# A change to a kernel

A Trainium2 kernel in Tile. Each change is traced through the code before it is run; then its result is given, and at the end why.

## The inputs

From the reference program:

~~~python
kernel_name = 'mk_gnn_resnorm_d1_gnn_r8_3df9fb'
_drawn_inputs = setup_inputs
def setup_inputs(seed: int=0):
    np.random.seed(seed)
    _w = jnp.asarray
    def _rec_inputs():
        import jax
        import jax.numpy as jnp
        _gk = jax.random.key(seed)
        x = -0.0006008 + 1.001 * jax.random.normal(jax.random.fold_in(_gk, 1), (6250, 128), jnp.float32)
        src = jax.random.randint(jax.random.fold_in(_gk, 2), (100000,), 0, 6250, jnp.int32)
        dst = jax.random.randint(jax.random.fold_in(_gk, 3), (100000,), 0, 6250, jnp.int32)
        _o = jnp.argsort(dst, stable=True)
        src = src[_o]
        dst = dst[_o]
        edge_attr_128 = 0.000167468 + 1.0002 * jax.random.normal(jax.random.fold_in(_gk, 11), (100000, 128), jnp.float32)
        return (x, src, dst, edge_attr_128)
    x, src, dst, edge_attr_128 = _rec_inputs()
    def _L0_gnn_setup():
        import jax, jax.numpy as jnp
        import numpy as np
        N_NODES = 2500
        N_EDGES = 40000
        D = 128
        LN_EPS = 1e-05
        key = jax.random.key(seed)
        k1, k2, k3, k4 = jax.random.split(key, 4)
        x = jax.random.normal(k1, (N_NODES, D), dtype=jnp.float32)
        edge_index = jax.random.randint(k2, (2, N_EDGES), 0, N_NODES, dtype=jnp.int64)
        edge_attr = jax.random.normal(k3, (N_EDGES, D), dtype=jnp.float32)
        W = jax.random.normal(k4, (3 * D, D), dtype=jnp.float32) / np.sqrt(3 * D)
        b = jnp.zeros((D,), dtype=jnp.float32)
        gamma = jnp.ones((D,), dtype=jnp.float32)
        beta = jnp.zeros((D,), dtype=jnp.float32)
        return {'x': x, 'edge_index': edge_index, 'edge_attr': edge_attr, 'W': W, 'b': b, 'gamma': gamma, 'beta': beta}
    _L0_gnn_all = _L0_gnn_setup()
    _L0_gnn_in = {k: v for k, v in _L0_gnn_all.items() if k in ('W', 'b', 'gamma', 'beta')}
    del _L0_gnn_all
    return {'x': x, 'src': src, 'dst': dst, 'edge_attr_128': edge_attr_128, 'L0_gnn_W': _L0_gnn_in['W'], 'L0_gnn_b': _L0_gnn_in['b'], 'L0_gnn_gamma': _L0_gnn_in['gamma'], 'L0_gnn_beta': _L0_gnn_in['beta']}
def setup_inputs(seed=0):
    import zlib
    import numpy as np
    out = dict(_drawn_inputs(seed))
    spreads = {'L0_gnn_b': (0.0, 0.1), 'L0_gnn_gamma': (1.0, 0.2), 'L0_gnn_beta': (0.0, 0.1)}
    factors = {}
    for name, (base, spread) in spreads.items():
        noise = np.random.default_rng([zlib.crc32(name.encode()), seed]).standard_normal(out[name].shape)
        drawn = base * np.exp(spread * noise) if base else spread * noise
        out[name] = jnp.asarray(drawn.astype(out[name].dtype))
    for name, factor in factors.items():
        out[name] = (out[name] * factor).astype(out[name].dtype)
    return out
~~~

## The kernel

This version passes the check below. Parts that the changes do not touch are left out, as marked.

~~~python
from contextlib import ExitStack
import concourse.bass as bass
import concourse.tile as tile
from concourse import mybir
from concourse._compat import with_exitstack
from concourse.masks import make_identity
F32 = mybir.dt.float32
BF16 = mybir.dt.bfloat16
F16 = mybir.dt.float16
I32 = mybir.dt.int32
AF = mybir.ActivationFunctionType
ALU = mybir.AluOpType
AX = mybir.AxisListType
P = 128
D = 128
LN_EPS = 1e-5
N = 6250
E = 100000
TILES = 782
LAST = E - (TILES - 1) * P
NB, BN = 50, 125
RUN = 8
NPAD = 6400
PT = 4
WN = 42
TABLES = [(0, 512), (0, 1536), (0, NPAD)]
PIECES = 196
TABLE_FROM = [0, 13, 45, PIECES]
HALF = PIECES // 2
BANKS = {"hp": 2, "sel": 3, "tr": 1}
# ... lines 31 to 40 stand in the diff
FN = 4
PG = 7
PG_AT = 192
XG = 4
ROW = 132
ACW = 130
MAGIC = 12582912.0
BIG = 1.0e4
TINY = 1.0e-12
def first_tiles():
    out = [0]
    for n, _, _, _ in SPLITS:
# ... lines 53 to 58 stand in the diff
    return t.unsqueeze(2).to_broadcast([t.shape[0], t.shape[1], n])
def row_bc(t, n):
    return t.unsqueeze(1).to_broadcast([t.shape[0], n, t.shape[1]])
def flat(t):
    return t.rearrange("p t d -> p (t d)")
def fast_path(ctx, tc, io, bad_d, found):
    nc = tc.nc
    first_tile = first_tiles()
    const = ctx.enter_context(tc.tile_pool(name="const", bufs=1))
    dram = ctx.enter_context(tc.tile_pool(name="dram", bufs=1, space=bass.MemoryType.DRAM))
    psum = ctx.enter_context(tc.tile_pool(name="psum", bufs=1, space=bass.MemoryType.PSUM))
    xb_d = [dram.tile([3, hi - lo, D], BF16, name=f"xb_d{k}") for k, (lo, hi) in enumerate(TABLES)]
    written = mybir.DependencyInfo(mybir.DependencyClass.Sync, mybir.DependencyReason.DATA)
    done = []
    def pe(i, cost=1):
# ... lines 74 to 81 stand in the diff
    early = ExitStack()
    setup = early.enter_context(tc.tile_pool(name="setup", bufs=1))
    proj_pool = early.enter_context(tc.tile_pool(name="proj", bufs=2))
    xT_of = {}
    def load_x(g, k):
        xT = proj_pool.tile([P, XG * P], F32, name="xT", bufs=3)
        n = min(XG * P, (NPAD, TABLES[1][1])[k] - g * XG * P)
        nc.sync.dma_start(xT[:, :n], io[("xT", "xN")[k]][:, g * XG * P:g * XG * P + n])
        xT_of[g, k] = xT
    n0 = SPLITS[0][3][0]
    b_bc = const.tile([P, D], F32, name="b_bc")
    gamma_bc = const.tile([P, D], F32, name="gamma_bc")
    beta_bc = const.tile([P, D], F32, name="beta_bc")
    w3 = const.tile([P, 3, D], F32, name="w3")
    w_in = io["W"].rearrange("(k p) d -> p k d", p=P)
    src_i = setup.tile([P, TILES], I32, name="src_i")
    dst_i = setup.tile([HALF, 2, PT * P], I32, name="dst_i")
    base_i = setup.tile([1, PIECES], I32, name="base_i")
    dst0_i = setup.tile([1, BY_PE, PT * P], I32, name="dst0_i")
    DG = 2
    held = {}
    def edge_feats(q):
        t0 = q * PT
        g = min(DG, PIECES - q)
        eT = edge.tile([P, DG * PT * P], F32, name="eT", bufs=3)
        for n in ([(0, g)] if q else [(i, 1) for i in range(g)]):
            c0, c1 = n[0] * PT * P, min((n[0] + n[1]) * PT * P, (TILES - t0) * P)
# ... lines 109 to 118 left out
    nc.scalar.dma_start(gamma_r, dram_ap(io["gamma"], 0, [[D, 1], [1, D]]))
    nc.sync.dma_start(src_i[:, :n0], io["srcT"][:, :n0])
    nc.scalar.dma_start(dst0_i, dram_ap(io["dstC"], 0, [[BY_PE * PT * P, 1], [PT * P, BY_PE],
# ... lines 122 to 133 left out
    def late_loads():
        nc.scalar.dma_start(w3[:, 0, :], w_in[:, 0, :])
        for t, v in ((b_bc, io["b"]), (beta_bc, io["beta"]), (gamma_bc, io["gamma"])):
            nc.scalar.dma_start(t, dram_ap(v, 0, [[0, P], [1, D]]))
# ... lines 138 to 148 left out
    beside_t = psum.tile([P, 512], F32, name="beside")
    beside, counts = beside_t[:, :PG_AT], beside_t[:, PG_AT:]
    iota_p, zero_p, at = beside[:, 0:P], beside[:, P:P + 1], beside[:, P + 8:P + 8 + NB]
    part = const.tile([P, 1], F32, name="part")
    before = const.tile([P, P], BF16, name="before")
# ... lines 154 to 157 left out
    minus_h = const.tile([P, P], BF16, name="minus_h")
    spare = const.tile([P, TMAX], F32, name="spare")
    part_w = const.tile([P, 1], F32, name="part_w")
    over_w = const.tile([P, 2], F32, name="over_w")
    def constants():
        nc.vector.tensor_copy(iota_p, iota_i)
        nc.vector.tensor_copy(iota_row, iota_i)
        nc.vector.tensor_copy(part, part_i)
        nc.vector.memset(zero_p, 0.0)
        nc.vector.tensor_scalar(over_w[:, 0:1], part, WN - 0.5, float(WN), op0=ALU.is_gt,
                                op1=ALU.mult)
        nc.vector.tensor_scalar(over_w[:, 1:2], part, 2 * WN - 0.5, float(WN), op0=ALU.is_gt,
                                op1=ALU.mult)
        nc.vector.tensor_scalar(before, iota_row, part, None, op0=ALU.is_gt)
        nc.vector.tensor_tensor(part_w, part, over_w[:, 0:1], op=ALU.subtract)
        nc.vector.tensor_tensor(part_w, part_w, over_w[:, 1:2], op=ALU.subtract)
        nc.vector.tensor_copy(ident_h, ident)
        nc.vector.tensor_scalar(minus_h, ident, -1.0, None, op0=ALU.mult)
    def more_constants():
        nc.vector.tensor_copy(ident_f16, ident)
        nc.vector.tensor_scalar(minus_f16, ident, -1.0, None, op0=ALU.mult)
        nc.vector.tensor_scalar(twice_f16, ident, 2.0, None, op0=ALU.mult)
    empty = const.tile([P, RUN, ROW], F32, name="empty")
    none = const.tile([P, 2], F32, name="none")
    nc.vector.memset(none[:, 0:1], 0.0)
    nc.vector.memset(none[:, 1:2], 200.0)
    def clean():
# ... lines 185 to 195 stand in the diff
    wmean = const.tile([P, 4], F32, name="wmean")
    w = const.tile([P, 3, D], F32, name="w")
    bias = const.tile([P, D], F32, name="bias")
    sgn_r = const.tile([1, D], BF16, name="sgn_r")
    def signs():
        nc.vector.tensor_scalar(gamma_r, gamma_r, 0.0, 2.0, op0=ALU.is_ge, op1=ALU.mult)
        nc.vector.tensor_scalar(sgn_r, gamma_r, -1.0, None, op0=ALU.add)
        spread = psum.tile([P, 512], F32, name="pa")[:, :D]
        nc.tensor.matmul(spread, ones_h[0:1, :], sgn_r, start=True, stop=True)
        nc.scalar.copy(sgn, spread)
    def weights(j0, j1):
        nc.vector.tensor_reduce(wsum[:, j0:j1], w3[:, j0:j1, :], axis=AX.X, op=ALU.add)
        nc.vector.tensor_scalar(wmean[:, j0:j1], wsum[:, j0:j1], 1.0 / D, None, op0=ALU.mult)
        for j in range(j0, j1):
            nc.vector.scalar_tensor_tensor(w[:, j, :], w3[:, j, :], wmean[:, j:j + 1], sgn,
                                           op0=ALU.subtract, op1=ALU.mult)
    def biases():
        nc.vector.tensor_reduce(wsum[:, 3:4], b_bc.unsqueeze(1), axis=AX.X, op=ALU.add)
        nc.vector.tensor_scalar(wmean[:, 3:4], wsum[:, 3:4], 1.0 / D, None, op0=ALU.mult)
        nc.vector.scalar_tensor_tensor(bias, b_bc, wmean[:, 3:4], sgn, op0=ALU.subtract,
                                       op1=ALU.mult)
    bkt = const.tile([P, TILES], F32, name="bkt")
    bkt_h = const.tile([P, TILES], BF16, name="bkt_h")
    sloc = const.tile([P, TILES], F32, name="sloc")
    src_f = setup.tile([P, TILES], F32, name="src_f")
    def source_blocks(t0, t1, part=None):
        c = slice(t0, t1)
# ... lines 223 to 234 left out
    def source_places(t0, t1, c):
# ... lines 236 to 238 left out
        for s, (_, k, _, _) in enumerate(SPLITS):
# ... lines 240 to 244 left out
        if t1 == TILES:
            for p0 in range(LAST, P, 32):
                nc.vector.memset(bkt_h[p0:p0 + 32, TILES - 1:TILES], 99.0)
# ... lines 248 to 262 left out
    def windows():
        nc.scalar.copy(flat(dst_f), flat(dst_i))
# ... lines 265 to 268 left out
        nc.gpsimd.dma_start(drel_d.rearrange("(p h) e -> p (h e)", h=2), flat(drel))
# ... lines 270 to 297 left out
    xa = tabs.tile([P, NB, 3 * D], BF16, name="xa")
    acc = tabs.tile([P, NB, ACW], F32, name="acc")
    n_proj = [-(-NB // XG), TABLES[1][1] // (XG * P)]
    n_banks = 0
    def store_part(xb_t, i):
        nc.sync.dma_start(dram_ap(xb_d[0], i * TABLES[0][1] * D, [[XG * D, P], [1, XG * D]]),
                          flat(xb_t[:, i]))
    def project(g, k):
# ... lines 306 to 309 left out
        name = ("sel", "sel", "tr", "sel")[n_banks % 4]
        n_banks += 1
        ps = psum.tile([P, XG, P], F32, name=name, bufs=BANKS[name])
        for j in range(m):
            nc.tensor.matmul(ps[:, j, :], xT[:, j * P:(j + 1) * P], w[:, min(k, 1), :],
                             start=j == 0, stop=j == m - 1, skip_group_check=True)
        yield
        full = ps[:, :m, :]
        if k == 0:
            o = [xa[:, t0:t0 + m, i * D:(i + 1) * D] for i in range(3)]
# ... lines 320 to 324 left out
        for i in range(2):
# ... lines 326 to 329 left out
            nc.tensor.matmul(full, minus_h, o[i], start=False, stop=True, skip_group_check=True)
            yield
        if g == 0 and k == 1:
# ... lines 333 to 335 left out
            nc.sync.dma_start(
                dram_ap(xb_d[1], 0, [[XG * D, P], [TABLES[1][1] * D, 3], [1, XG * D]]),
# ... lines 338 to 341 left out
        if k == 1:
            n0 = g * XG * P
            for (lo, hi), t in zip(TABLES[:2], xb_d):
                if lo <= n0 < hi:
                    nc.sync.dma_start(
                        dram_ap(t, (n0 - lo) * D, [[XG * D, P], [(hi - lo) * D, 3], [1, XG * D]]),
                        xb_t.rearrange("p i t d -> p i (t d)"))
        if k == 2:
            nc.sync.dma_start(
                dram_ap(xb_d[2], t0 * D, [[NB * D, P], [NPAD * D, 3], [1, m * D]]),
                xb_t[:, :, :m, :].rearrange("p i t d -> p i (t d)"))
        yield
    room = [const.tile([P, NB], F32, name=f"room{s}") for s in range(len(SPLITS))]
# ... lines 355 to 357 left out
    def places(s, t0, T):
        cap = SPLITS[s][1] * P
# ... lines 360 to 365 left out
        early = t0 < SPLITS[0][3][0] + SPLITS[0][3][1]
        parts = [(0, NB)] if early else [(0, NB // 2), (NB // 2, NB)]
        for b0, b1 in parts:
            nc.vector.tensor_tensor(oh_v[:, b0:b1, :], row_bc(bkt_h[:, t0:t0 + T], b1 - b0),
                                    col_bc(iota_p[:, b0:b1], T), op=ALU.is_equal)
            yield
        for b0, b1 in parts:
            nc.vector.tensor_tensor_scan(flat(sc_v[:, b0:b1, :]), flat(oh_v[:, b0:b1, :]),
                                         zero_p.to_broadcast([P, (b1 - b0) * T]),
                                         sc_v[:, b0 - 1, T - 1:T] if b0 else 0.0,
# ... lines 376 to 387 left out
        nc.vector.tensor_tensor(at, room[s], ps[:, 0:NB], op=ALU.add)
        nc.vector.tensor_tensor(room[s], room[s], ps[:, NB:2 * NB], op=ALU.add)
        nc.vector.tensor_tensor(at, at, end[:, :NB], op=ALU.subtract)
        for b0, b1 in parts:
            nc.vector.tensor_tensor(far_v[:, b0:b1, :], oh_v[:, b0:b1, :],
                                    col_bc(at[:, b0:b1], T), op=ALU.mult)
            if not early:
                nc.scalar.activation(flat(sc_v[:, b0:b1, :]), flat(sc_v[:, b0:b1, :]), AF.Square)
# ... lines 396 to 404 left out
        else:
# ... lines 406 to 411 left out
            for k, (wt, v, back) in enumerate(terms):
                for b in range(0, NB, PG):
# ... lines 414 to 417 left out
                    nc.tensor.matmul(sums[:, skip:c1 - c0], wt, row,
                                     start=(k == 0 and b == 0),
                                     stop=(k == len(terms) - 1 and b + PG >= NB),
                                     skip_group_check=True)
# ... lines 422 to 441 left out
    def check_early():
        n = place_pool.tile([P, NB], F32, name="n_edges")
        nc.vector.tensor_scalar(n, room[0], SPLITS[0][2] - 0.5, None, op0=ALU.is_gt)
        nc.vector.tensor_reduce(bad[:, 4:5], n.unsqueeze(1), axis=AX.X, op=ALU.max)
    def check_room(s):
        for s, r in [(s, room[s])]:
            _, k, f, _ = SPLITS[s]
# ... lines 449 to 465 left out
    HS, HG = 9, 3
    hs_of = [const.tile([P, HG * PT, ROW], F32, name=f"hs{i}") for i in range(HS // HG)]
    for h in hs_of:
        nc.gpsimd.memset(h[:, :, D:ROW], 0.0)
# ... lines 470 to 475 left out
    def edge_loads(q):
# ... lines 477 to 483 left out
        if q >= BY_PE:
            c1 = g * PT * P
            nc.sync.dma_start(
                db[:, :c1], dram_ap(drel_d, t0 * P, [[0, P], [1, c1]]))
# ... lines 488 to 499 left out
    def edge_hot(q):
# ... lines 501 to 505 left out
        if q < BY_PE:
            db = psum.tile([P, PT * P], F32, name="sel", bufs=BANKS["sel"])
# ... lines 508 to 511 left out
    def edges(s, q):
# ... lines 513 to 517 left out
        hp = psum.tile([P, PT, P], F32, name="hp", bufs=2)
        for j in range(m):
            at = slice(j * P, (j + 1) * P)
            pe(nc.tensor.matmul(hp[:, j, :], eT[:, at], w[:, 2, :], start=j == 0, stop=False,
                                skip_group_check=True), 4)
        for j in range(m):
            at = slice(j * P, (j + 1) * P)
            pe(nc.tensor.matmul(hp[:, j, :], oh[:3 * WN, at], win[:3 * WN, :],
                                start=False, stop=j == m - 1, skip_group_check=True))
        held["hp", q] = hp
    def evict(s, q):
        t0 = q * PT
        m = min(PT, TILES - t0)
        hs, hp = hs_all[q % HS], held.pop(("hp", q))
        if q % HG == 0:
            fill(q, HG)
        nc.scalar.copy(hs[:, :m, 0:D], hp[:, :m, :])
# ... lines 535 to 537 left out
    def scatters(n, tied):
        total, seen, at = sum(c for _, c in done), 0, []
        for i, c in done:
            seen += c
            while len(at) < n and seen * n >= (len(at) + 1) * total:
                at.append(i)
        done.clear()
        for k, (s, q, j) in enumerate(waiting[:n]):
            t = q * PT + j
            parts = P if t < TILES - 1 else LAST
            i = nc.gpsimd.indirect_dma_start(
                out=sorted_d[s][:, :],
                out_offset=bass.IndirectOffsetOnAxis(ap=place_i[:parts, t:t + 1], axis=0),
                in_=hs_all[q % HS][:parts, j, :], in_offset=None,
            )
            if tied:
                tc.add_manual_dep(i.ins, at[k].name, written, reason="rows behind products")
            tc.declare_no_dep(i.ins, group=f"scatter{s}", reason="rows of different edges")
            tc.add_to_no_dep_group(f"scatter{s}", i.ins)
            if q < EARLY:
                tc.declare_no_dep(i.ins, group="clear", reason="see check_early")
                tc.add_to_no_dep_group("early", i.ins)
        del waiting[:n]
    late = {}
    def open_late():
        early.close()
        late["blk"] = ctx.enter_context(tc.tile_pool(name="blk", bufs=2))
        late["fin"] = ctx.enter_context(tc.tile_pool(name="fin", bufs=2))
        late["turn"] = 0
        late["msg"] = [late["blk"].tile([P, KMAX, ACW], F32, name=f"msg{i}", bufs=1)
                       for i in range(MS)]
        for m in late["msg"]:
            nc.vector.memset(m[:, :, D:ACW], 1.0)
# ... lines 571 to 577 stand in the diff
    beta2 = const.tile([P, D], F32, name="beta2")
    rg = const.tile([P, D], F32, name="rg")
    def cuts():
        t = beta2
        nc.vector.tensor_tensor(g2, gamma_bc, sgn, op=ALU.mult)
        nc.vector.tensor_scalar(t, g2, 1.0e-30, None, op0=ALU.max)
        nc.vector.reciprocal(rg, t)
        nc.vector.tensor_tensor(t, rg, beta_bc, op=ALU.mult)
        nc.vector.tensor_scalar(t, t, -1.0, BIG, op0=ALU.mult, op1=ALU.min)
        nc.vector.tensor_scalar(cut, t, -BIG, None, op0=ALU.max)
        nc.vector.tensor_scalar(t, t, BIG, None, op0=ALU.is_ge)
        nc.vector.scalar_tensor_tensor(t, g2, TINY, t, op0=ALU.is_lt, op1=ALU.max)
        nc.vector.tensor_reduce(bad[:, 5:6], t.unsqueeze(1), axis=AX.X, op=ALU.max)
    AB = 4
    n_xs = -(-NB // AB)
    def acc_load(i):
        b0, m = i * AB, min(AB, NB - i * AB)
        nc.sync.dma_start(acc[:, b0:b0 + m, 0:D],
                          io["xblk"][:, b0 * D:(b0 + m) * D].rearrange("p (b d) -> p b d", d=D))
    def acc_scale(i0, i1):
        if i0 == 0:
            nc.vector.memset(acc[:, :, D:ACW], 0.0)
            late["rg"] = psum.tile([P, PT, P], F32, name="sel", bufs=BANKS["sel"])[:, 0, :]
            nc.vector.tensor_copy(late["rg"], rg)
        for i in range(i0, i1):
            b0, m = i * AB, min(AB, NB - i * AB)
# ... lines 604 to 627 stand in the diff
            self.ohe = blk.tile([P, KMAX, P], F32, name="ohe", bufs=4)
            nc.vector.tensor_tensor(self.ohe[:, :k, :],
                                    self.hl[:, :k, D:D + 1].to_broadcast([P, k, P]),
                                    row_bc(iota_p, k), op=ALU.is_equal)
        def turn(self):
            self.ohn = late["blk"].tile([P, KMAX, P], BF16, name="ohn", bufs=2)
            half = self.ohe.bitcast(BF16)
            for j0, m in [(0, self.k)]:
                tr = psum.tile([P, PT, P], F32, name="tr", bufs=BANKS["tr"]).bitcast(BF16)
                tr = tr.rearrange("p t (h d) -> p (t h) d", h=2)
                for j in range(m):
                    pe(nc.tensor.transpose(tr[:, j, :], half[:, j0 + j, 1::2], ident_h))
                self.tr = tr
        def turned(self):
            nc.scalar.copy(self.ohn[:, :self.k, :], self.tr[:, :self.k, :])
        def seed(self, g):
            j0, m = self.groups[g]
            self.sel[g] = psum.tile([P, PT, P], F32, name="sel", bufs=BANKS["sel"])
            nc.scalar.copy(self.sel[g][:, :m, :], self.hl[:, j0:j0 + m, 0:D])
        def pick(self, g):
            j0, m = self.groups[g]
            if g in self.sel:
                sel = self.sel[g]
            else:
                name = "hp" if (g + self.p * len(self.groups)) % 2 else "sel"
                sel = psum.tile([P, PT, P], F32, name=name, bufs=BANKS[name])
                nc.tensor.matmul(sel[:, :m, :], ident, self.hl[:, j0:j0 + m, 0:D], start=True,
# ... lines 655 to 665 stand in the diff
            sq = blk.tile([P, PT, P], F32, name="sq")
            for j in range(m):
                nc.scalar.activation(sq[:, j, :], self.sel[g][:, j, :], AF.Square,
                                     accum_out=ss[:, j:j + 1])
            std = blk.tile([P, PT], F32, name="std", bufs=4)
            nc.scalar.activation(std[:, :m], ss[:, :m], AF.Sqrt, bias=eps, scale=1.0 / D)
            self.std[g] = std
        def root(self, g):
            m = self.groups[g][1]
            self.rstd[g] = late["blk"].tile([P, PT], F32, name="rstd", bufs=4)
            nc.vector.reciprocal(self.rstd[g][:, :m], self.std[g][:, :m])
        def scale(self, g):
            j0, m = self.groups[g]
            rstd = self.rstd[g]
            for j in range(m):
                nc.vector.scalar_tensor_tensor(self.msg[:, j0 + j, 0:D], self.sel[g][:, j, :],
                                               rstd[:, j:j + 1], cut, op0=ALU.mult, op1=ALU.max)
        def sums(self, i=0):
            k = self.kp
# ... lines 685 to 694 stand in the diff
                                    op=ALU.add)
    beta_p = counts[:, 0:D]
    def beta_row():
        nc.vector.tensor_copy(beta_p, beta_bc)
# ... lines 699 to 714 stand in the diff
            nc.vector.tensor_tensor(self.ohe[:, :k, :],
                                    self.hl[:, :k, D:D + 1].to_broadcast([P, k, P]),
                                    row_bc(iota_p, k), op=ALU.is_equal)
        def turn(self):
            self.ohn = late["blk"].tile([P, KMAX, P], BF16, name="ohn", bufs=2)
            half = self.ohe.bitcast(BF16)
            tr = psum.tile([P, PT, P], F32, name="tr", bufs=BANKS["tr"]).bitcast(BF16)
            self.tr = tr.rearrange("p t (h d) -> p (t h) d", h=2)
            for j in range(self.k):
                nc.tensor.transpose(self.tr[:, j, :], half[:, j, 1::2], ident_h)
        def turned(self):
            nc.scalar.copy(self.ohn[:, :self.k, :], self.tr[:, :self.k, :])
        def seed(self, g, engine):
            j0, m = g * self.kp, self.kp
            name = "hp" if (self.p0 + g) % 4 == 3 else "sel"
            sel = psum.tile([P, PT, P], F32, name=name, bufs=BANKS[name])
            if engine is nc.scalar:
                nc.scalar.copy(sel[:, :m, :], self.hl[:, j0:j0 + m, 0:D])
            else:
                nc.tensor.matmul(sel[:, :m, :], ident, self.hl[:, j0:j0 + m, 0:D], start=True,
                                 stop=False, skip_group_check=True)
            self.sel[g] = sel
        def pick(self, g, engine=None):
            j0, m = g * self.kp, self.kp
# ... lines 739 to 749 stand in the diff
            for g in range(self.n):
                sq = blk.tile([P, PT, P], F32, name="sq")
                for j in range(self.kp):
                    jj = g * self.kp + j
                    nc.scalar.activation(sq[:, j, :], self.sel[g][:, j, :], AF.Square,
                                         accum_out=ss[:, jj:jj + 1])
            self.std = blk.tile([P, KMAX], F32, name="std8", bufs=3)
            nc.scalar.activation(self.std[:, :self.k], ss[:, :self.k], AF.Sqrt, bias=eps,
                                 scale=1.0 / D)
        def root(self):
            self.rstd = late["blk"].tile([P, KMAX], F32, name="rstd8", bufs=3)
            nc.vector.reciprocal(self.rstd[:, :self.k], self.std[:, :self.k])
            self.msg = late["msg"][late["turn"] % MS]
            late["turn"] += 1
        def scale(self, g):
            for j in range(self.kp):
                jj = g * self.kp + j
                nc.vector.scalar_tensor_tensor(self.msg[:, jj, 0:D], self.sel[g][:, j, :],
                                               self.rstd[:, jj:jj + 1], cut, op0=ALU.mult,
                                               op1=ALU.max)
        def sums(self, g):
            if (self.p0 + g) % 2:
                pa_t = psum.tile([P, PT, P], F32, name="hp", bufs=BANKS["hp"])
                pa = flat(pa_t)
            else:
# ... lines 775 to 784 stand in the diff
            nc.vector.tensor_tensor(acc[:, b:b + 2, :], acc[:, b:b + 2, :], self.pa[g],
                                    op=ALU.add)
        def begin(self, engine):
            b0, m = self.b0, self.m
            y = late["fin"].tile([P, FN, D], F32, name="y", bufs=4)
            self.y = y[:, :m, :]
            engine.tensor_tensor(self.y, acc[:, b0:b0 + m, 0:D], row_bc(g2, m), op=ALU.mult)
        def stats(self):
            self.total = late["fin"].tile([P, FN], F32, name="total", bufs=4)
            for j in range(self.m):
                nc.vector.scalar_tensor_tensor(self.y[:, j, :], beta_p,
                                               acc[:, self.b0 + j, D:D + 1], self.y[:, j, :],
                                               op0=ALU.mult, op1=ALU.add,
                                               accum_out=self.total[:, j:j + 1])
        def var(self):
            fin = late["fin"]
            fsq = late["blk"].tile([P, PT, P], F32, name="sq")
            var = fin.tile([P, FN], F32, name="var", bufs=2)
            for j in range(self.m):
                nc.scalar.activation(fsq[:, j, :], self.y[:, j, :], AF.Square, scale=-float(D),
                                     bias=self.total[:, j:j + 1], accum_out=var[:, j:j + 1])
            self.fstd = fin.tile([P, FN], F32, name="fstd", bufs=3)
            nc.scalar.activation(self.fstd[:, :self.m], var[:, :self.m], AF.Sqrt, bias=eps,
                                 scale=1.0 / D ** 3)
        def norm(self):
            fin, m = late["fin"], self.m
            self.frstd = fin.tile([P, FN], F32, name="frstd", bufs=3)
            nc.vector.reciprocal(self.frstd[:, :m], self.fstd[:, :m])
            self.shift = fin.tile([P, FN], F32, name="shift", bufs=3)
            nc.vector.scalar_tensor_tensor(self.shift[:, :m], self.total[:, :m], -1.0 / D,
                                           self.frstd[:, :m], op0=ALU.mult, op1=ALU.mult)
        def end(self, last=None):
# ... lines 817 to 829 left out
            nc.sync.dma_start(io["out"][:, self.b0 * D:(self.b0 + m) * D], flat(y))
    n_split = len(SPLITS)
    def run(g, n=1):
        for _ in range(n):
# ... lines 834 to 836 left out
    for s in range(n_split):
        t = first_tile[s]
        for T in SPLITS[s][3]:
# ... lines 840 to 846 left out
    def warm_up(n):
        for _ in range(n):
            ps = psum.tile([P, PT, P], F32, name="hp", bufs=2)
            nc.tensor.matmul(flat(ps), ones_h, row_bc(ones_h, PT), start=True, stop=True)
# ... lines 851 to 899 left out
    for n, (want, g, T, s) in enumerate(pieces):
# ... lines 901 to 919 left out
    for s in range(n_split - 1):
        n = 0 if SPLITS[s][1] > 2 else TWINS if s == n_split - 2 else NB // 4
# ... lines 922 to 949 left out
    def work(n):
        nonlocal n_steps
        for _ in range(n):
# ... lines 953 to 975 left out
    def clear_pairs(s, n):
        for p0 in range(cleared[s], min(cleared[s] + n, NB // 2)):
            i = clear(s, p0, 1, nc.sync)
# ... lines 979 to 981 left out
            cleared[s] = p0 + 1
    ahead = 3
    for s, (n_tiles, _, _, _) in enumerate(SPLITS):
        p0, p1 = first_tile[s] // PT, -(-first_tile[s + 1] // PT)
        slots = p1 - p0
        for i in range(slots):
            q = p0 + i
# ... lines 989 to 1028 left out
    units = [Unit(sum(sizes[:i]), n) for i, n in enumerate(sizes)]
    n = len(units)
    late["turn"] = len(pairs)
    def at(i):
        return 0 <= i < n
    def tail(i):
        u = lambda j: units[i + j]
        if at(i - 1):
            u(-1).root()
            u(-1).scale(0)
        if at(i):
            u(0).pick(0)
        if at(i - 1) and u(-1).n > 1:
            u(-1).scale(1)
        if at(i):
            if u(0).n > 1:
                u(0).pick(1, nc.scalar if i <= 3 else None)
        if at(i + 2):
            u(2).ones()
            if at(i + 4):
                u(4).load()
        if at(i - 3):
            u(-3).var()
        if at(i + 1):
            u(1).turn()
        if at(i):
            u(0).square()
        if at(i + 1):
            u(1).turned()
        if at(i - 1):
            for g in range(u(-1).n):
                u(-1).sums(g)
                u(-1).add(g)
            u(-1).begin(nc.gpsimd)
        if at(i - 2):
            u(-2).stats()
        if at(i - 3):
            u(-3).norm()
            u(-3).end()
    n_tail = 4 * (len(pairs) - 1) + LEAD + 4
    work(n_tail - n_steps)
    for i in range(3):
        units[i].load()
    work(3)
    units[0].ones()
    units[3].load()
    work(1)
    units[0].turn()
    work(1)
    units[0].turned()
    work(1)
    units[0].pick(0, nc.scalar)
    units[1].ones()
    work(2)
    units[1].turn()
    units[0].square()
    work(n_tail + 11 - n_steps)
    assert not steps_at and not others and all(cleared[s] == NB // 2 for s in cleared)
    units[2].ones()
    units[4].load()
    units[1].turned()
    for i in range(1, n - 1):
        tail(i)
    tc.no_sync_barrier()
    tc.mark_branch_hint_location("general", "LikelyTaken", engines=(
        mybir.EngineType.PE, mybir.EngineType.DVE, mybir.EngineType.Activation,
        mybir.EngineType.Pool, mybir.EngineType.SP))
    a, b, c, d = units[-4:]
    assert c.n == d.n == 1
    c.root()
    c.scale(0)
    d.pick(0)
    d.square()
    a.var()
    c.sums(0)
    d.root()
    d.scale(0)
    d.sums(0)
    c.add(0)
    c.begin(nc.gpsimd)
    a.norm()
    a.end()
    b.stats()
    b.var()
    d.add(0)
    d.begin(nc.vector)
    d.stats()
    d.var()
    c.stats()
    c.var()
    for u in (b, d, c):
        u.norm()
        u.end(nc.scalar if u is d else nc.vector)
    order.close()
@with_exitstack
def gnn_resnorm_kernel(ctx, tc, io):
    nc = tc.nc
    keep = ctx.enter_context(tc.tile_pool(name="keep", bufs=1))
    bad_t = keep.tile([1, 1], I32, name="bad_t")
    with ExitStack() as inner:
        found = []
        fast_path(inner, tc, io, bad_t, found)
    with tc.If(found[0] > 0, preferred_fallthrough_block=True, label="general"):
        with ExitStack() as inner:
            general_path(inner, tc, io)
G_CHUNK = 16
G_GROUP = 4
G_NODES = 8
def general_path(ctx, tc, io):
    nc = tc.nc
    src, dst, ea = io["src"], io["dst"], io["ea"]
    n_rows = -(-(N + P) // P) * P
    zrows = n_rows // P
    const = ctx.enter_context(tc.tile_pool(name="g_const", bufs=1))
    dram = ctx.enter_context(tc.tile_pool(name="g_dram", bufs=1, space=bass.MemoryType.DRAM))
    psum = ctx.enter_context(tc.tile_pool(name="g_psum", bufs=2, space=bass.MemoryType.PSUM))
    xa_d = dram.tile([N, D], F32, name="g_xa_d")
    xb_d = dram.tile([N, D], F32, name="g_xb_d")
    tables = [dram.tile([n_rows, D], F32, name=f"g_acc{k}") for k in range(G_GROUP)]
    groups = [(b0, min(G_NODES, NB - b0)) for b0 in range(0, NB, G_NODES)]
    def by_block(t, b0, n):
        return dram_ap(t, b0 * D, [[NB * D, BN], [D, n], [1, D]])
    x_sb = const.tile([P, NB, D], F32, name="g_x_sb")
    nc.sync.dma_start(flat(x_sb), io["xblk"])
# ... lines 1153 to 1161 left out
    for t, v in ((b_bc, io["b"]), (gamma_bc, io["gamma"]), (beta_bc, io["beta"])):
        nc.scalar.dma_start(t, dram_ap(v, 0, [[0, P], [1, D]]))
# ... lines 1164 to 1167 left out
    before = const.tile([P, P], F32, name="g_before")
    nc.vector.tensor_scalar(before, kmm, 0.0, None, op0=ALU.is_ge)
# ... lines 1170 to 1173 left out
    with tc.tile_pool(name="g_node", bufs=2) as node:
# ... lines 1175 to 1178 left out
        for b0, n in groups:
            xa = node.tile([P, G_NODES, D], F32, name="g_xa")
            xb = node.tile([P, G_NODES, D], F32, name="g_xb")
            for j in range(n):
                pt = psum.tile([P, G_GROUP, D], F32, name="g_pt")
                nc.tensor.transpose(pt[:, 0, :BN], x_sb[:BN, b0 + j, :], ident[:BN, :BN])
                xT = node.tile([P, D], F32, name="g_xT")
                nc.scalar.copy(xT[:, :BN], pt[:, 0, :BN])
                ph = psum.tile([P, G_GROUP, D], F32, name="g_ph")
                nc.tensor.matmul(ph[:BN, 0:2, :], xT[:, :BN], wn, start=True, stop=True)
                nc.vector.tensor_tensor(xa[:BN, j, :], ph[:BN, 0, :], b_bc[:BN], op=ALU.add)
                nc.scalar.copy(xb[:BN, j, :], ph[:BN, 1, :])
            for t, o in ((xa, xa_d), (xb, xb_d)):
                nc.sync.dma_start(by_block(o, b0, n), t[:BN, :n, :])
# ... lines 1193 to 1196 left out
        parts = P if n else E - e0
        chunks.append((e0, parts, max(n, 1)))
        e0 += parts * max(n, 1)
    def rows_ap(t, row0, parts, per_part, row):
        return dram_ap(t, row0 * row, [[per_part * row, parts], [1, per_part * row]])
    with tc.tile_pool(name="g_load", bufs=2) as load, tc.tile_pool(name="g_work", bufs=2) as work:
        for e0, parts, n in chunks:
            et = load.tile([P, G_CHUNK, D], F32, name="g_et")
            nc.sync.dma_start(flat(et[:parts, :n, :]), rows_ap(ea, e0, parts, n, D))
# ... lines 1206 to 1210 left out
            nc.sync.dma_start(srow[:parts, :parts * n],
                              dram_ap(src, e0, [[0, parts], [1, parts * n]]))
# ... lines 1213 to 1218 left out
            for j0 in range(0, n, G_GROUP):
                m = min(G_GROUP, n - j0)
                ga = work.tile([P, G_GROUP, D], F32, name="g_ga")
                gb = work.tile([P, G_GROUP, D], F32, name="g_gb")
                for t, tab, ix in ((ga, xa_d, si), (gb, xb_d, di)):
                    for j in range(m):
                        nc.gpsimd.indirect_dma_start(
                            out=t[:parts, j, :], out_offset=None, in_=tab[:, :],
                            in_offset=bass.IndirectOffsetOnAxis(
                                ap=ix[:parts, j0 + j:j0 + j + 1], axis=0),
# ... lines 1229 to 1231 left out
                for j in range(m):
                    nc.vector.scalar_tensor_tensor(
                        same[:parts, j, :parts], srow_t[:, j0 + j, :],
                        sf[:parts, j0 + j:j0 + j + 1], before[:parts, :parts],
# ... lines 1236 to 1238 left out
                nc.vector.scalar_tensor_tensor(
                    first[:parts, :m], count[:parts, :m], 1.5, soff[:parts, j0:j0 + m],
# ... lines 1241 to 1245 left out
                pt = psum.tile([P, G_GROUP, D], F32, name="g_pt")
                for j in range(m):
                    nc.tensor.transpose(pt[:, j, :parts], et[:parts, j0 + j, :],
# ... lines 1249 to 1251 left out
                ph = psum.tile([P, G_GROUP, D], F32, name="g_ph")
# ... lines 1253 to 1278 left out
                msg = work.tile([P, G_GROUP, D], F32, name="g_msg")
                nc.scalar.activation(msg[:parts, :m, :], z[:parts, :m, :], AF.Relu)
                pm = psum.tile([P, G_GROUP, D], F32, name="g_pm")
                for j in range(m):
                    nc.tensor.matmul(pm[:parts, j, :], same[:parts, j, :parts], msg[:parts, j, :],
# ... lines 1284 to 1292 left out
    with tc.tile_pool(name="g_fin", bufs=2) as fin:
        for b0, n in groups:
            accs = []
            for k, t in enumerate(tables):
                a = fin.tile([P, G_NODES, D], F32, name=f"g_a{k}")
                (nc.sync, nc.scalar)[k % 2].dma_start(a[:BN, :n, :], by_block(t, b0, n))
                accs.append(a[:BN, :n, :])
            a0 = accs[0]
            for a in accs[1:] + [x_sb[:BN, b0:b0 + n, :]]:
# ... lines 1302 to 1315 left out
            nc.sync.dma_start(io["out"][:BN, b0 * D:(b0 + n) * D], flat(y[:BN, :n, :]))
# ... lines 1317 to 1350 left out
~~~

## The check

Each version is built for the chip and then run in the instruction-level simulator with its race detector on. The run must end, and the outputs must be finite and agree with the reference within bounds. A version can fail by a data race, a semaphore race, a deadlock, NaN or inf, wrong values, a read of memory that it has not written, or a refusal by the build. The simulator fills memory that was never written with NaN and refuses most reads of bytes that still belong to an earlier tile. Tile gives a tile its slot at its first write; tiles of one tag take their slots in the order in which the code first writes them, while other ready work may be reordered; a deadlock over slots is found when the kernel is built. The race detector takes semaphore waits and drains, with what follows from them, as order. Queue order serves between TensorE's matmuls and transposes, except in the row-tile case below; on another engine it does not order a compute instruction's write after an earlier compute instruction's read, whatever the distance. It also counts as data races, when nothing orders them, two engines on one PSUM bank and 32-partition quadrant, reads included; two matmuls from different row tiles of one tiling mode into one bank and quadrant; and two Pool instructions in which different Q7 cores both read or both write the same 16 partitions, the cores being counted from each operand's start partition. A wait on an engine's compute instruction covers its earlier compute instructions. Most reads of SBUF or PSUM bytes last written under another tensor's name are refused, padding included.

## Change 1, to the kernel above

~~~diff
--- before.py
+++ after.py
@@ -31,10 +31,11 @@
 SPLITS = [(168, 4, 320, [12, 24, 44, 44, 44]),
           (124, 3, 192, [42, 42, 40]),
           (124, 3, 192, [42, 42, 40]),
-          (124, 3, 192, [42, 42, 40]),
           (80, 2, 128, [40, 40]),
           (80, 2, 128, [40, 40]),
-          (82, 2, 128, [42, 40])]
+          (80, 2, 128, [40, 40]),
+          (68, 2, 128, [34, 34]),
+          (58, 1.5, 96, [30, 28])]
 EARLY = 19
 TMAX = 44
 BY_PE = 4
@@ -53,6 +54,12 @@
         out.append(out[-1] + n)
     assert out[-1] == TILES
     return out
+def pair_rows(s):
+    return int(2 * SPLITS[s][1]) * P
+def shares(kp, j):
+    if j % 2 == 0 and j == kp - 1:
+        return [(h, slice(h * P // 2, (h + 1) * P // 2)) for h in range(2)]
+    return [(j % 2, slice(0, P))]
 def dram_ap(t, offset, ap):
     return bass.AP(tensor=t.tensor, offset=t.offset + offset, ap=ap)
 def col_bc(t, n):
@@ -74,8 +81,8 @@
         done.append((i.ins, cost))
         return i
     drel_d = dram.tile([PIECES, PT * P], BF16, name="drel_d")
-    sorted_d = [dram.tile([NB * k * P + n * P, ROW], F32, name=f"sorted{s}")
-                for s, (n, k, _, _) in enumerate(SPLITS)]
+    sorted_d = [dram.tile([NB // 2 * pair_rows(s) + n * P, ROW], F32, name=f"sorted{s}")
+                for s, (n, _, _, _) in enumerate(SPLITS)]
     tabs = ctx.enter_context(tc.tile_pool(name="tabs", bufs=1))
     place_pool = ctx.enter_context(tc.tile_pool(name="place", bufs=1))
     edge = ctx.enter_context(tc.tile_pool(name="edge", bufs=2))
@@ -185,11 +192,11 @@
         nc.scalar.copy(flat(empty), none[:, 0:1].to_broadcast([P, RUN * ROW]))
         nc.scalar.copy(empty[:, :, D], none[:, 1:2].to_broadcast([P, RUN]))
     def clear(s, p0, n, queue):
-        _, k, f, _ = SPLITS[s]
-        parts = 2 * (k * P - f) // RUN
+        f, rows = SPLITS[s][2], pair_rows(s)
+        parts = (rows - 2 * f) // RUN
         return queue.dma_start(
-            dram_ap(sorted_d[s], 2 * (p0 * k * P + f) * ROW,
-                    [[RUN * ROW, parts], [2 * k * P * ROW, n], [1, RUN * ROW]]),
+            dram_ap(sorted_d[s], (p0 * rows + 2 * f) * ROW,
+                    [[RUN * ROW, parts], [rows * ROW, n], [1, RUN * ROW]]),
             row_bc(flat(empty[:parts, :, :]), n))
     sgn = const.tile([P, D], F32, name="sgn")
     wsum = const.tile([P, 4], F32, name="wsum")
@@ -571,7 +578,7 @@
         for _ in range(BANKS["sel"]):
             sel = psum.tile([P, PT, P], F32, name="sel", bufs=BANKS["sel"])
             nc.tensor.matmul(flat(sel), ones_h, row_bc(ones_h, PT), start=True, stop=True)
-    KMAX = 2 * max(k for _, k, _, _ in SPLITS)
+    KMAX = int(2 * max(k for _, k, _, _ in SPLITS))
     MS = 2
     cut = const.tile([P, D], F32, name="cut")
     g2 = const.tile([P, D], F32, name="g2")
@@ -604,24 +611,30 @@
             nc.vector.tensor_tensor(acc[:, b0:b0 + m, 0:D], acc[:, b0:b0 + m, 0:D],
                                     row_bc(late["rg"], m), op=ALU.mult)
     loaded = {}
+    def load_rows(s, p, rows):
+        k, at = pair_rows(s) // P, p * pair_rows(s) * ROW
+        m = k // 2 * 2
+        nc.sync.dma_start(flat(rows[:, :m, :]),
+                          dram_ap(sorted_d[s], at, [[m * ROW, P], [1, m * ROW]]))
+        if m < k:
+            for h, c in shares(k, m):
+                nc.sync.dma_start(rows[c, m, :],
+                                  dram_ap(sorted_d[s], at + (m * P + h) * ROW,
+                                          [[2 * ROW, P // 2], [1, ROW]]))
     def load_pairs(s, p, n):
-        k = 2 * SPLITS[s][1]
+        k = pair_rows(s) // P
         rows = late["blk"].tile([P, KMAX, ROW], F32, name="hl", bufs=4)
         for i in range(n):
-            nc.sync.dma_start(flat(rows[:, i * k:(i + 1) * k, :]),
-                              dram_ap(sorted_d[s], (p + i) * k * P * ROW,
-                                      [[k * ROW, P], [1, k * ROW]]))
+            load_rows(s, p + i, rows[:, i * k:(i + 1) * k, :])
         loaded[s, p] = rows
     class Pairs:
         def __init__(self, turn, s, p, n):
-            self.s, self.p, self.n, self.kp = s, p, n, 2 * SPLITS[s][1]
+            self.s, self.p, self.n, self.kp = s, p, n, pair_rows(s) // P
             self.k = n * self.kp
             self.msg = late["msg"][turn % MS]
             m = -(-self.k // -(-self.k // PT))
             self.groups = [(j0, min(m, self.k - j0)) for j0 in range(0, self.k, m)]
             self.sel, self.std, self.rstd = {}, {}, {}
-        def block(self, j):
-            return 2 * (self.p + j // self.kp) + j % 2
         def ones(self):
             blk, k = late["blk"], self.k
             self.hl = loaded.pop((self.s, self.p))
@@ -655,11 +668,12 @@
                                  stop=False, skip_group_check=True)
                 self.sel[g] = sel
             for j in range(m):
-                b = self.block(j0 + j)
-                for i in range(3):
-                    pe(nc.tensor.matmul(sel[:, j, :], self.ohn[:, j0 + j, :],
-                                        xa[:, b, i * D:(i + 1) * D], start=False,
-                                        stop=j == m - 1 and i == 2, skip_group_check=True))
+                p, jj = self.p + (j0 + j) // self.kp, (j0 + j) % self.kp
+                for h, c in shares(self.kp, jj):
+                    for i in range(3):
+                        pe(nc.tensor.matmul(sel[c, j, :], self.ohn[:, j0 + j, c],
+                                            xa[:, 2 * p + h, i * D:(i + 1) * D], start=False,
+                                            stop=j == m - 1 and i == 2, skip_group_check=True))
         def square(self, g):
             blk, m = late["blk"], self.groups[g][1]
             ss = blk.tile([P, PT], F32, name="ss", bufs=4)
@@ -685,10 +699,11 @@
             pa_t = psum.tile([P, 512], F32, name="pa")
             self.pa = pa_t[:, :2 * ACW].rearrange("p (h d) -> p h d", h=2)
             for h in range(2):
-                for j in range(h, k, 2):
-                    pe(nc.tensor.matmul(self.pa[:, h, :], self.ohe[:, i * k + j, :],
-                                        self.msg[:, i * k + j, :],
-                                        start=(j == h), stop=(j == k - 2 + h)), 4)
+                parts = [(j, c) for j in range(k) for g, c in shares(k, j) if g == h]
+                for j, c in parts:
+                    pe(nc.tensor.matmul(self.pa[:, h, :], self.ohe[c, i * k + j, :],
+                                        self.msg[c, i * k + j, :],
+                                        start=(j == h), stop=(j == parts[-1][0])), 4)
         def add(self, i=0):
             b = 2 * (self.p + i)
             nc.vector.tensor_tensor(acc[:, b:b + 2, :], acc[:, b:b + 2, :], self.pa,
@@ -699,16 +714,14 @@
     class Unit:
         def __init__(self, p0, n):
             self.p0, self.n, self.s = p0, n, len(SPLITS) - 1
-            self.kp = 2 * SPLITS[self.s][1]
+            self.kp = pair_rows(self.s) // P
             self.k, self.b0, self.m = n * self.kp, 2 * p0, 2 * n
             self.sel = {}
         def load(self):
             self.hl = late["blk"].tile([P, KMAX, ROW], F32, name="hl", bufs=4)
             for i in range(self.n):
                 j0 = i * self.kp
-                nc.sync.dma_start(flat(self.hl[:, j0:j0 + self.kp, :]),
-                                  dram_ap(sorted_d[self.s], (self.p0 + i) * self.kp * P * ROW,
-                                          [[self.kp * ROW, P], [1, self.kp * ROW]]))
+                load_rows(self.s, self.p0 + i, self.hl[:, j0:j0 + self.kp, :])
         def ones(self):
             k = self.k
             self.ohe = late["blk"].tile([P, KMAX, P], F32, name="ohe", bufs=4)
@@ -739,11 +752,12 @@
             self.seed(g, engine)
             sel = self.sel[g]
             for j in range(m):
-                b = 2 * (self.p0 + g) + j % 2
-                for i in range(3):
-                    nc.tensor.matmul(sel[:, j, :], self.ohn[:, j0 + j, :],
-                                     xa[:, b, i * D:(i + 1) * D], start=False,
-                                     stop=j == m - 1 and i == 2, skip_group_check=True)
+                for h, c in shares(m, j):
+                    for i in range(3):
+                        nc.tensor.matmul(sel[c, j, :], self.ohn[:, j0 + j, c],
+                                         xa[:, 2 * (self.p0 + g) + h, i * D:(i + 1) * D],
+                                         start=False, stop=j == m - 1 and i == 2,
+                                         skip_group_check=True)
         def square(self):
             blk = late["blk"]
             ss = blk.tile([P, KMAX], F32, name="ss8", bufs=3)
@@ -775,10 +789,11 @@
                 pa = psum.tile([P, 512], F32, name="pa")
             pa = pa[:, :2 * ACW].rearrange("p (h d) -> p h d", h=2)
             for h in range(2):
-                for j in range(h, self.kp, 2):
+                parts = [(j, c) for j in range(self.kp) for i, c in shares(self.kp, j) if i == h]
+                for j, c in parts:
                     jj = g * self.kp + j
-                    nc.tensor.matmul(pa[:, h, :], self.ohe[:, jj, :], self.msg[:, jj, :],
-                                     start=(j == h), stop=(j == self.kp - 2 + h))
+                    nc.tensor.matmul(pa[:, h, :], self.ohe[c, jj, :], self.msg[c, jj, :],
+                                     start=(j == h), stop=(j == parts[-1][0]))
             self.pa = {**getattr(self, "pa", {}), g: pa}
         def add(self, g):
             b = self.b0 + 2 * g
~~~

### Trace

1. Hunks in order.
- `SPLITS`: eight entries; the last, `(58, 1.5, 96, [30, 28])`, has a fractional k.
- `pair_rows(s)` gives rows per block pair; `shares(kp, j)` splits the last even j of an odd kp into partition halves 0:64 and 64:128.
- `sorted_d`: DRAM shape from `NB // 2 * pair_rows(s)`.
- `clear`: `parts`, offset and pair step from `rows`; reads `empty`.
- `KMAX`: wrapped in `int`.
- `load_rows`, `load_pairs`: DMAs into tag `hl`, with two half-partition DMAs for odd k.
- `Pairs.__init__`: `kp` from `pair_rows`; `block` removed.
- `Pairs.pick`, `Unit.pick`: matmuls into `sel[c, j, :]` (PSUM tags `sel`, `hp`).
- `Pairs.sums`, `Unit.sums`: matmuls of `ohe[c, ...]` and `msg[c, ...]` into `pa` (tags `pa`, `hp`).
- `Unit.__init__`, `Unit.load`: `kp`, `load_rows`.

2. Counts. 168+124+124 = 416; 416+240 = 656; 656+68+58 = 782 = `TILES`, so the assert in `first_tiles` holds. The inner lists sum: 34+34 = 68, 30+28 = 58, each at most `TMAX = 44`. First tiles 0, 168, 292, 416, 496, 576, 656, 724 divide by `PT = 4`. In pieces: 42, 73, 104, 124, 144, 164, 181, end 196 = `PIECES`. `KMAX = int(2*4) = 8`, unchanged.

3. Fractional k. `pair_rows(7) = int(3.0)*128 = 384`, so `kp = 3`. `sorted_d[7]` has 25·384 + 58·128 = 9600 + 7424 = 17024 rows, an integer. For integer k, 25·2k·128 equals the old `NB * k * P`. `cap = SPLITS[s][1] * P` becomes 192.0, a float. Its uses, the loop in `source_places`, the body of `check_room` and the step schedule for eight splits are left out.

4. `clear`, s = 7. `parts = (384 − 192)//8 = 24`. Pair p0 clears rows p0·384+192 to p0·384+383: 24 partitions of 8 rows. Last pair 24: rows 9408 to 9599, inside 17024. For s = 6, `(512 − 256)//8 = 32`, the old `2*(256−128)//8`. Rows 0 to 191 of a pair are not cleared and depend on the scatter filling f = 96 places per block. The mean load is about 58·128/50 ≈ 148, between 96 and the cap 192. The lines that test this are left out.

5. `load_rows`, s = 7. k = 3, m = 2. The first DMA gives partition p rows 2p and 2p+1, covering rows 0 to 255 into slots j = 0, 1. Then `shares(3, 2)` yields (0, 0:64) and (1, 64:128). For h = 0: rows 256, 258, … 382 into partitions 0 to 63 of slot 2. For h = 1: rows 257 … 383 into partitions 64 to 127. The old layout puts block parity on row parity (`j % 2` with even k), and the new one keeps it: even rows go to h = 0. Every byte of `hl[:, 0:3, :]` is written by these three DMAs before `ones` reads `hl[:, :k, D:D+1]`. With n = 2, k = 6 ≤ 8. `flat(rows[:, :2, :])` is contiguous per partition. For even k, m = k and the single DMA equals the old one.

6. Even kp in `Pairs`. `shares` splits only when j is even and j = kp−1, so for kp = 4, 6, 8 it returns `(j % 2, 0:128)`. In `pick`, `2*p + h` with `jj % 2` equals the removed `block`, since kp is even. In `sums`, parts for h are j = h, h+2, …, and the last is k−2+h. The printed uses of the last split are in `Unit` (`self.s = len(SPLITS) - 1`).

7. `Unit.pick`, kp = 3. j = 0 and 1 write all 128 partitions. j = 2 writes `sel[0:64, 2, :]` from `ohn[:, j0+2, 0:64]` and `sel[64:128, 2, :]` from `ohn[:, j0+2, 64:128]`. Both operands start at partition 0 with K = 128; the outputs start at 0 and 64, legal column positions. These are column tiles on different quadrants, not row tiles, so queue order serves. Operands are bf16 SBUF, output fp32 PSUM. Are the written-bits right? With the matmul seed, `start=True` covers `sel[:, :3, :]` on all four quadrants and sets those columns; the halves then add. With the scalar seed, the bits must already be set on columns 0 to 383, which are a subset of the old 0 to 511; which units take which bank depends on lines left out. `stop` now appears on both halves; the Trainium skill, "PSUM — Partial Sum Buffer", states that `last_mm` has no observable effect. `turn` fills 6 of 8 slots of `tr`, and `turned` copies those 6.

8. `Unit.sums`, kp = 3, run by hand. For h = 0, `parts` = [(0, 0:128), (2, 0:64)]; for h = 1, [(1, 0:128), (2, 64:128)]. TensorE receives:
- A: `pa[:, 0, :]`, rows 0:128, start.
- B: `pa[:, 0, :]`, `ohe[0:64, jj]`, `msg[0:64, jj]`, stop.
- C: `pa[:, 1, :]`, rows 0:128, start.
- D: `pa[:, 1, :]`, `ohe[64:128, jj]`, `msg[64:128, jj]`, stop.

Values: C's start clears the bank's bits after group 0 is complete, and data stays. D adds on C's columns 130 to 259. Both operands of D start at partition 64, so the tile position matches. The sums are right if the order holds.

9. Does the order hold? `pa[:, :2 * ACW]` is 260 fp32 columns of one `[P, 512]` tile, a single bank, whether tag `pa` or `hp`. B and D both contract 64 rows and write all 128 output partitions: same tiling mode, row positions 0 and 64, same bank, all four quadrants. The check counts "two matmuls from different row tiles of one tiling mode into one bank and quadrant" as a race, and queue order does not serve across row tiles. Disjoint columns do not help, as the rule goes by bank and quadrant; the PSUM page of the Trainium skill leaves synchronisation between row tiles to software. Is there a wait between B and D? Tile gives two TensorE instructions queue order only, and the remedy of a separate PSUM tile per row tile is not taken here. C stands between them, but it is a matmul on the same queue, neither a drain nor a wait on B. D's inputs come from VectorE: `ohe` from `ones`, and `msg[:, jj, 0:D]` from `scale`. B reads the same slot jj, written by the same instructions, which precede B and do not depend on it. So D's waits cover nothing of B. No `add_manual_dep` appears in `sums`. B and D are unordered for the detector, in the first `sums(0)` of `tail(1)` and in every later unit.

10. Remaining places. `square` writes `sq[:, j, :]` for j < 3 ≤ `PT`, and `ss[:, :k]` fully before the `Sqrt`. `msg[:, :, D:ACW]` is set to 1.0 in `open_late`; pad rows carry index 200 in column D, so their one-hot is zero. `add` reads `pa` on VectorE after the matmuls, a cross-engine edge that Tile guards. One more `room` tile costs 224 bytes per partition (200, padded); no PSUM tag is added.

11. Weighing. The printed lines show layout, bounds and values consistent for the odd kp. The pair B, D of step 9 occurs on every schedule and is certain once the tail is reached. A build refusal through the float `cap`, the retimed schedule, or a builder check on the half-row matmuls would come earlier, but rests on unseen lines. The forecast is a data race on the `pa` bank between row tiles 0 and 64.

Verdict before the run: it fails with a data race (chance of passing: 22 in 100).

### Result

The version failed with a data race.

~~~text
PsumBankConflict: PSUM bank conflict (core 0): PE WRITE(pa_18039) and the earlier PE WRITE(pa_18039) both use PSUM bank 3, partitions 0-31, and nothing orders them: the earlier instruction is PE instruction #11844 and engine PE is only synchronized with PE instructions through #11781. PSUM collision: two Tensor Engine matmuls from different row tiles (stationary operands at SBUF partitions 0 and 64, tiling mode 64x128) write the same PSUM bank quadrant (partitions 0-127 and 0-127) without ordering. The PE array runs different row tiles of one tiling mode concurrently; on trn2 this is NRT error 1004 (PSUM_COLLISION) at 4 or more fp32 columns per matmul and silently wrong sums at 1-2 columns.
Prior Instruction I-18041 :  PE Matmult wait:S[DVE_49]>=2256 out=[dt.float32@pa_18039_set:[[512, 128], [1, 130]]] in=[dt.float32@msg1_2561_set+260:[[1040, 64], [1, 130]], dt.float32@ohe_17900_set+256:[[1024, 64], [1, 128]]] start_tensor_calc=False stop_tensor_calc=True tile_size=(64, 128) tile_position=(0, 0) 
Current Instruction I-18043 :  PE Matmult out=[dt.float32@pa_18039_set+130:[[512, 128], [1, 130]]] in=[dt.float32@msg1_2561_set+66820:[[1040, 64], [1, 130]], dt.float32@ohe_17900_set+65792:[[1024, 64], [1, 128]]] start_tensor_calc=False stop_tensor_calc=True tile_size=(64, 128) tile_position=(64, 0)  update:S[PE_49]+=4
~~~

## Trying a fix

Step 9 found it: I-18041, the prior instruction, is B at `tile_position=(0, 0)`; I-18043, the current one, is D at (64, 0). Both write `pa_18039` in bank 3. The repair lets D contract 128 rows, with its lower rows zeroed in a spare `ohe` slot; `Pairs.sums` gets the same.

~~~diff
--- before.py
+++ after.py
@@ -628,4 +628,12 @@
             load_rows(s, p + i, rows[:, i * k:(i + 1) * k, :])
         loaded[s, p] = rows
+    def upper_ones(ohe, kp, n):
+        k, h = n * kp, P // 2
+        if kp % 2:
+            assert k + n <= KMAX
+            nc.vector.memset(ohe[0:h, k:k + n, :], 0.0)
+            nc.vector.tensor_copy(ohe[h:P, k:k + n, :], ohe[h:P, kp - 1:k:kp, :])
+    def whole(c, jj, spare_jj):
+        return (slice(0, P), spare_jj) if c.start else (c, jj)
     class Pairs:
         def __init__(self, turn, s, p, n):
@@ -643,4 +651,5 @@
                                     self.hl[:, :k, D:D + 1].to_broadcast([P, k, P]),
                                     row_bc(iota_p, k), op=ALU.is_equal)
+            upper_ones(self.ohe, self.kp, self.n)
         def turn(self):
             self.ohn = late["blk"].tile([P, KMAX, P], BF16, name="ohn", bufs=2)
@@ -702,6 +711,7 @@
                 parts = [(j, c) for j in range(k) for g, c in shares(k, j) if g == h]
                 for j, c in parts:
-                    pe(nc.tensor.matmul(self.pa[:, h, :], self.ohe[c, i * k + j, :],
-                                        self.msg[c, i * k + j, :],
+                    r, o = whole(c, i * k + j, self.k + i)
+                    pe(nc.tensor.matmul(self.pa[:, h, :], self.ohe[r, o, :],
+                                        self.msg[r, i * k + j, :],
                                         start=(j == h), stop=(j == parts[-1][0])), 4)
         def add(self, i=0):
@@ -729,4 +739,5 @@
                                     self.hl[:, :k, D:D + 1].to_broadcast([P, k, P]),
                                     row_bc(iota_p, k), op=ALU.is_equal)
+            upper_ones(self.ohe, self.kp, self.n)
         def turn(self):
             self.ohn = late["blk"].tile([P, KMAX, P], BF16, name="ohn", bufs=2)
@@ -793,5 +804,6 @@
                 for j, c in parts:
                     jj = g * self.kp + j
-                    nc.tensor.matmul(pa[:, h, :], self.ohe[c, jj, :], self.msg[c, jj, :],
+                    r, o = whole(c, jj, self.k + g)
+                    nc.tensor.matmul(pa[:, h, :], self.ohe[r, o, :], self.msg[r, jj, :],
                                      start=(j == h), stop=(j == parts[-1][0]))
             self.pa = {**getattr(self, "pa", {}), g: pa}
~~~

Only row position 0 remains in the 64-row mode; D becomes a full-array matmul like A and C, so no two row tiles of one mode meet. Units of two pairs use 6 + 2 = 8 slots of `ohe`, exactly `KMAX`, and no tile is added. Zero weights meet finite `msg` rows. The remaining risk is a fault that the race hid, such as values from the half-column picks or the fractional cap in left-out lines. Chance of passing: 77 in 100.

The patched version passed the check.

It was not run on a chip. The patch cures the fault: D now spans 128 rows, with zero weights on partitions 0 to 63, so no two row tiles of one tiling mode meet. It gives up D's half-row contraction, adds two VectorE instructions to each unit (all have `kp` = 3) and, at two pairs, fills all 8 `ohe` slots. In `Pairs`, where the printed splits have an even `kp`, the mend does nothing, so the run did not test it.

## Why change 1 failed

The deciding rule, from the message and the Trainium skill, "PSUM — Partial Sum Buffer": different row tiles of one tiling mode may not write one bank and quadrant unordered, at disjoint columns either. These matmuls write 130 columns each, so a chip would be harmed if the two overlapped; whether they would, with C between them, was not run. The kernel before the change also shared the bank between both h, but every matmul spanned 128 rows, one row tile, where queue order serves.

The trace in hindsight. Step 9 decided it, and it holds. That the reported pair is the `sums(0)` of `tail(1)` is likely, not stated.

Steps 3, 4 and 7 rested on left-out lines: the uses of the float `cap`, the fill test, the bank of the scalar seed. The run reaching the simulator settles step 11's doubt about a build refusal. The patched version keeps `SPLITS`, `clear`, `load_rows` and `pick`, so those doubts close for the check only. No second fault showed.

To carry over. When a change slices a matmul's `lhsT` and `rhs` to part of the partitions, list each matmul's start partition and output bank: two of the same tile size with different start partitions must not write one PSUM bank and quadrant on queue order alone, even at disjoint columns and with a full-row matmul between them.
